# Layer-1 attention: denominator low-half work moved between engines in the common path, Pool loop split by window kind, single attention product form

A Trainium2 kernel in raw Bass, reviewed for correctness before it was run.

## The reference

~~~python
import numpy as np
import jax
import jax.numpy as jnp
def _softmax(x, axis=-1):
    return jax.nn.softmax(x, axis=axis)
def _gelu(x):
    return jax.nn.gelu(x, approximate=True)
def _silu(x):
    return jax.nn.silu(x)
def _sigmoid(x):
    return jax.nn.sigmoid(x)
def _layernorm(x, axis=-1, eps=1e-5):
    m = jnp.mean(x, axis=axis, keepdims=True)
    v = jnp.var(x, axis=axis, keepdims=True)
    return (x - m) / jnp.sqrt(v + eps)
def _scatter_add(tgt, idx, src, axis=0):
    return tgt.at[idx].add(src)
def _segment_sum(src, seg, n):
    return jax.ops.segment_sum(src, seg, n)
kernel_name = 'mk_adj_resnorm_d2_adj_128_08a8eb'
def setup_inputs(seed: int = 0):
    np.random.seed(seed)
    _w = jnp.asarray
    def _rec_inputs():
        import jax
        import jax.numpy as jnp
        _gk = jax.random.key(seed)
        x = -0.000929 + 1 * jax.random.normal(jax.random.fold_in(_gk, 1), (2708, 128), jnp.float32)
        _w = (1.0 + jnp.arange(2708, dtype=jnp.float32)) ** -0.5
        _w = _w / _w.mean()
        _pij = jnp.clip(0.00590842 * _w[:, None] * _w[None, :], 0.0, 1.0)
        _a = jax.random.uniform(jax.random.fold_in(_gk, 2), (2708, 2708)) < _pij
        _af = _a.astype(jnp.float32)
        adj = _af
        return x, adj
    x, adj = _rec_inputs()
    def _L0_gnn_setup():
        import jax, jax.numpy as jnp
        import numpy as np
        N, D = (8192, 128)
        EDGE_PROB = 0.005
        COS_EPS = 1e-08
        key = jax.random.key(seed)
        kx, ka = jax.random.split(key)
        x = jax.random.normal(kx, (N, D), dtype=jnp.float32)
        adj = (jax.random.uniform(ka, (N, N)) < EDGE_PROB).astype(jnp.float32)
        return {'t': jnp.float32(0.0), 'x': x, 'adj': adj, 'alpha': jnp.float32(0.5), 'beta': jnp.float32(1.0)}
    _L0_gnn_all = _L0_gnn_setup()
    _L0_gnn_in = {k: v for k, v in _L0_gnn_all.items() if k in ('t', 'alpha', 'beta', )}
    del _L0_gnn_all
    def _L1_gnn_setup():
        import jax, jax.numpy as jnp
        import numpy as np
        N_NODE = 4096
        N_FEA_IN = 128
        N_FEA_OUT = 128
        key = jax.random.key(seed)
        k_x, k_a, k_w, k_att = jax.random.split(key, 4)
        stdv_w = 1.0 / np.sqrt(N_FEA_OUT)
        stdv_a = 1.0 / np.sqrt(2 * N_FEA_OUT)
        X = jax.random.normal(k_x, (N_NODE, N_FEA_IN), dtype=jnp.float32)
        A = jax.random.uniform(k_a, (N_NODE, N_NODE), dtype=jnp.float32)
        W = jax.random.uniform(k_w, (N_FEA_IN, N_FEA_OUT), minval=-stdv_w, maxval=stdv_w, dtype=jnp.float32)
        a = jax.random.uniform(k_att, (1, 2 * N_FEA_OUT), minval=-stdv_a, maxval=stdv_a, dtype=jnp.float32)
        return {'X': X, 'A': A, 'W': W, 'a': a}
    _L1_gnn_all = _L1_gnn_setup()
    _L1_gnn_in = {k: v for k, v in _L1_gnn_all.items() if k in ('W', 'a', )}
    del _L1_gnn_all
    return {
        "x": x,
        "adj": adj,
        "L0_gnn_t": _L0_gnn_in["t"],
        "L0_gnn_alpha": _L0_gnn_in["alpha"],
        "L0_gnn_beta": _L0_gnn_in["beta"],
        "L1_gnn_W": _L1_gnn_in["W"],
        "L1_gnn_a": _L1_gnn_in["a"],
    }
def reference(x, adj, L0_gnn_t, L0_gnn_alpha, L0_gnn_beta, L1_gnn_W, L1_gnn_a):
    import jax
    import jax.numpy as jnp
    def _L0_gnn_ref(t, x, adj, alpha, beta):
        import jax, jax.numpy as jnp
        import numpy as np
        N, D = (8192, 128)
        EDGE_PROB = 0.005
        COS_EPS = 1e-08
        deg = jnp.clip(adj.sum(axis=1), 1.0)
        dis = deg ** (-0.5)
        adj_norm = dis[:, None] * adj * dis[None, :]
        diffusion = adj_norm @ x - x
        norms = jnp.maximum(jnp.linalg.norm(x, axis=-1), COS_EPS)
        sim = x @ x.T / (norms[:, None] * norms[None, :])
        attn = jax.nn.softmax(beta * sim * adj, axis=1)
        attn = jax.lax.stop_gradient(attn)
        return diffusion + jax.nn.sigmoid(alpha) * (attn @ x - x)
    def _L1_gnn_ref(X, A, W, a):
        import jax, jax.numpy as jnp
        import numpy as np
        N_NODE = 4096
        N_FEA_IN = 128
        N_FEA_OUT = 128
        XW = jnp.matmul(X, W)
        f = W.shape[1]
        s_col = jnp.matmul(XW, a[0, :f])
        s_row = jnp.matmul(XW, a[0, f:])
        Z1 = jax.nn.leaky_relu(s_row[:, None] + s_col[None, :], negative_slope=0.01)
        den = jnp.exp(Z1)
        num = jnp.matmul(A, den)
        att = jnp.where(num != 0, den / jnp.where(num != 0, num, 1.0), 0.0)
        H = jnp.matmul(A, jnp.matmul(att, XW))
        return H
    x = _layernorm(x + _L0_gnn_ref(L0_gnn_t, x, adj, L0_gnn_alpha, L0_gnn_beta), axis=-1)
    x = _layernorm(x + _L1_gnn_ref(x, adj, L1_gnn_W, L1_gnn_a), axis=-1)
    return x
_drawn_inputs = setup_inputs
def setup_inputs(seed=0):
    import zlib
    import numpy as np
    out = dict(_drawn_inputs(seed))
    spreads = {}
    factors = {}
    for name, (base, spread) in spreads.items():
        noise = np.random.default_rng([zlib.crc32(name.encode()), seed]).standard_normal(out[name].shape)
        drawn = base * np.exp(spread * noise) if base else spread * noise
        out[name] = jnp.asarray(drawn.astype(out[name].dtype))
    for name, factor in factors.items():
        out[name] = (out[name] * factor).astype(out[name].dtype)
    return out
~~~

## The kernel before

This version passed the check below.

Parts that the change does not touch are left out, as marked.

~~~python
from contextlib import ExitStack
import concourse.bass as bass
from concourse import mybir
P = 128
N = 2708
T = 22
NP = T * P
D = 128
LAST = N - (T - 1) * P
CH = [(c * 452, min(452, N - c * 452)) for c in range(6)]
NC = len(CH)
GRP = [(g * 4, min(4, T - g * 4)) for g in range(6)]
PAIR = [(2 * g, 2) for g in range(T // 2)]
SL = [(0, 6), (6, 6), (12, 6), (18, 4)]
UNITS = [(jt, c) for jt in range(T) for c in range(NC)]
NU = len(UNITS)
XS = 1024.0
SLOPE = 0.01
R1N = 11264
DEG = 456
EARLY = 11
HB = 5
RW = 452
LN_EXP_SET = 6
WN = 2
DS = WN + 1
EMPTY = -2.0 ** 30
MAGIC = 1.5 * 2.0 ** 23
NV5 = 5
TINY = 2.0 ** -64
EMAX = 80.0
NB = 4 * T
LOROWS = 96
BETA_PLAIN = 16.0
LN_EPS = 1e-5
COS_EPS = 1e-8
ALU = mybir.AluOpType
ACT = mybir.ActivationFunctionType
AX = mybir.AxisListType
# ... lines 40 to 45 left out
class Waiting:
# ... lines 47 to 49 left out
    def wait_ge(self, sem, value):
        if value > self.met.get(id(sem), 0):
            self.met[id(sem)] = value
            self.eng.wait_ge(sem, value)
    def covered(self):
        return dict(self.met)
    def only(self, met):
        self.met = dict(met)
class Chain:
# ... lines 59 to 67 left out
def adj_resnorm2_kernel(nc, x, adjT, alpha, beta, W, a, rowk, out):
    with ExitStack() as ctx:
        def sb(name, shape, dt=F32):
            return ctx.enter_context(nc.sbuf_tensor(name, shape, dt))
        def sem(name):
            return ctx.enter_context(nc.semaphore(name))
        AT = sb("AT", [P, T, NP], FP8)
        AW = sb("AW", [P, 3, WN, N], FP8)
        FR = sb("FR", [P, 4256])
        EM = sb("EM", [P, T * D // 2])
        R1 = sb("R1", [P, R1N])
        X = sb("X", [P, NP])
        AO = sb("AO", [P, NP])
        XN = sb("XN", [P, NP])
# ... lines 82 to 89 left out
        TL = sb("TL", [P, 2 * RW])
        XW2 = sb("XW2", [P, 4, 2, D], BF16)
        hb = ring[:, 0:HB, 0:D]
        U = sb("U", [P, P], BF16)
# ... lines 94 to 101 left out
        RF = ring[:, :, :].rearrange("p s w -> p (s w)")
# ... lines 103 to 109 left out
        PSALL = ctx.enter_context(nc.psum_tensor("PSALL", [P, 8, 512], F32))
# ... lines 111 to 115 left out
        AOT = R1[:, NP:2 * NP]
        ES = R1[:, 2 * NP:3 * NP]
# ... lines 118 to 154 left out
        NDEN = T + 2 * DS
        den_f = R1[:, DEN0:DEN0 + T * P]
        den_f3 = den_f.rearrange("p (t j) -> p t j", t=T)
        den_w = R1[:, DEN0:DEN0 + NDEN * P].rearrange("p (t j) -> p t j", t=NDEN)
        den_h = R1[:, DEN0:DEN0 + NDEN * P].bitcast(BF16).rearrange("p (t j c) -> p t j c", t=NDEN, c=2)
        RB1 = DEN0 + NDEN * P
        erb = R1[:, RB1:RB1 + N]
        emptied = EM[:, :].bitcast(BF16)
        sums = [FR[0:NB, q * RW:(q + 1) * RW] for q in range(3)]
        tab = R1[:, RB1 + N:RB1 + N + N // 2].bitcast(BF16)
        rest = RB1 + N + N // 2
        cb3 = cb.rearrange("p (t j) -> p t j", t=T)
        pairs = [RF[:, 0:2 * RW], RF[:, 2 * RW:4 * RW], FR[:, 1408:1408 + 2 * RW], RF[:, 4 * RW:6 * RW]]
        NZ = 4
        tL = [R1[:, rest:rest + 2 * RW], TL[:, :]]
        YT = R1[:, 0:NP]
        xpY = R1[:, 2 * NP:3 * NP].bitcast(FP16).rearrange("p (t c d) -> p t c d", t=T, c=2)
        bcol, sig, eal, mone = sm[:, 0:1], sm[:, 1:2], sm[:, 2:3], sm[:, 3:4]
        braw, araw = sm[:, 4:5], sm[:, 5:6]
        half, mhalf = sm[:, 7:8], sm[:, 8:9]
        tiny = sm[:, 9:10]
        mark = sm[0:1, 13:14]
        onec, colsum = sm[:, 15:16], sm[:, 11:12]
        pm, top = sm[:, 16:17], sm[0:1, 17:18]
        up_x, down_x, up_y, down_y = (sm[:, q:q + 1] for q in range(18, 22))
        sq, nrm, rn, deg, dis, rs, rrs, scol, srow, cs, _, _, l_w = (st[:, i, :] for i in range(13))
        selr = ring[:, 2, 0:P]
        onesb = RF[:, 2180:2180 + P // 2].bitcast(BF16)
        baseN, pcol = nrm, sm[:, 12:13]
        c99, isempty = rs, FR[:, 4216:4216 + T]
        negc = deg
        orow = ring[0:1, 5, 0:P]
        base = sq
        xx = AO3
        s_x, s_w = sem("s_x"), sem("s_w")
        s_AT = [sem(f"s_AT{i}") for i in range(T)]
        s_ATd, s_iota = sem("s_ATd"), sem("s_iota")
# ... lines 192 to 213 left out
        s_both, s_padr, s_lexp, s_thr, s_sU, s_eU, s_wU, s_whi, s_w88, s_blocks = (
            sem(n) for n in ("s_both", "s_padr", "s_lexp", "s_thr", "s_sU", "s_eU", "s_wU", "s_whi", "s_w88", "s_blocks"))
        s_cball, s_cbc, s_mask, s_count, s_win, s_tabs, s_pick, s_ebias, s_tabh, s_tab = (
            sem(n) for n in ("s_cball", "s_cbc", "s_mask", "s_count", "s_win", "s_tabs", "s_pick", "s_ebias",
                             "s_tabh", "s_tab"))
# ... lines 219 to 226 left out
        ATd = nc.dram_tensor("ATd", (NP, N // 2), BF16, kind="Internal").ap()
        XWd = nc.dram_tensor("XWd", (NP, D), F32, kind="Internal").ap()
# ... lines 229 to 231 left out
        V, S, G, TE = nc.vector, nc.scalar, nc.gpsimd, nc.tensor
        CONST, ID_OK, PC_OK = 14, 2, 4
        SMALL = [(Wt[:, :], W), (ac, a), (kc[:, :], rowk),
                 (braw, beta.broadcast_to([P, 1])), (araw, alpha.broadcast_to([P, 1]))]
        W_IN = 16 * len(SMALL)
        TAIL = 4
# ... lines 238 to 241 left out
        STEPS = [(kind, t) for t in range(T - 5) for kind in range(2)]
        STEPS += [(kind, t) for kind in (1, 0) for t in range(T - 5, T)]
        STEP = {s: n for n, s in enumerate(STEPS)}
        KEY = [(rcb[:, 0, :], srow), (rcb[:, 1, :], scol)]
        def less_no(n):
            return sum(1 + (t > 0) for _, t in STEPS[:n])
        def wide_of(v):
            (c0, _), (c1, w1) = CH[2 * (v % 3)], CH[2 * (v % 3) + 1]
            return c0, c1 + w1 - c0
        def z_of(v):
            return pairs[v % NZ][:, 0:wide_of(v)[1]]
        def halves_of(v):
            both = z_of(v).bitcast(BF16).rearrange("p (n c) -> p n c", c=2)
            return both[:, :, 1], both[:, :, 0]
        NV = NU // 2
        LAG = 3
        WIN = 5
        FIRST = 4
        out_bank = [(it + 6) % 8 for it in range(T)]
        OBANK, CBANK, EBANK = (6, 4), (2, 3, 4, 5, 0, 1), (4, 5, 7, 4, 5, 7)
        CORDER = (4, 5, 0, 1, 2, 3)
# ... lines 263 to 289 left out
        def _(eng):
# ... lines 291 to 322 left out
            gp.wait_ge(s_xh, 1)
            G.tensor_tensor(xl[:, 4:T, :], X3[:, 4:T, :], xh[:, 4:T, :], ALU.subtract).then_inc(s_xlrest, 1)
            def attention(shifted):
                if shifted:
# ... lines 327 to 356 left out
            for it in range(T):
# ... lines 358 to 370 left out
                gp.wait_ge(s_rstd, 2 * it + 2)
                G.tensor_scalar(AO3[0:m, it, :], hc[0:m, s, :], mean, rstd, ALU.subtract, ALU.mult).then_inc(s_x1, 1)
            gp.wait_ge(s_xw, len(PAIR))
            gp.wait_ge(s_rc, len(PAIR))
# ... lines 375 to 382 left out
            gp.wait_ge(s_ao, 12)
            def fetch_xw(t):
                G.indirect_dma_start(out=XWs[:, t, :], out_offset=None, in_=XWd,
                                     in_offset=bass.IndirectOffsetOnAxis(ap=idx[:, 1, t:t + 1], axis=0)
                                     ).then_inc(s_AT[t], 16)
            def fetch_rows(jt):
                gp.wait_ge(s_idxw, 1 if jt < FIRST else 2)
                if jt >= 3:
                    gp.wait_ge(s_num, 6 * (jt - 2))
                for q in range(WN):
                    G.indirect_dma_start(out=AW2[:, jt % 3, q, :], out_offset=None, in_=ATd,
                                         in_offset=bass.IndirectOffsetOnAxis(ap=idxw[:, q, jt:jt + 1], axis=0)
                                         ).then_inc(s_AW[jt % 3], 16)
            def split_xw(t):
                gp.wait_ge(s_AT[t], 32)
                if t >= 4:
                    gp.wait_ge(s_y, 3 * (t - 3))
                G.tensor_copy(XW2[:, t % 4, 1, :], XWs[:, t, :]).then_inc(s_xws, 1)
                gp.wait_ge(s_xws, 2 * t + 1)
                G.tensor_tensor(XW2[:, t % 4, 0, :], XWs[:, t, :], XW2[:, t % 4, 1, :], ALU.subtract).then_inc(s_xws, 1)
            gp.wait_ge(s_ATd, 32)
            gp.wait_ge(s_idxc, 1)
            for t in range(6):
                fetch_xw(t)
            for jt in range(2):
                fetch_rows(jt)
            for t in range(2):
                split_xw(t)
            for jt in range(2, T):
                if jt + 4 < T:
                    fetch_xw(jt + 4)
                split_xw(jt)
                fetch_rows(jt)
            gp.wait_ge(s_y, NV)
            gp.wait_ge(s_sub, NV)
            G.memset(YT[:, N:NP], 0.0).then_inc(s_pad, 1)
            for it in range(T):
                m = rows_of(it)
                h = hb[0:m, it % HB, :]
                mean, var, rstd = moments(it)
                gp.wait_ge(s_tail1, TAIL * it + 4)
                G.tensor_scalar(rstd, var, LN_EPS, None, ALU.add).then_inc(s_rstd1, 1)
                gp.wait_ge(s_rstd1, 2 * it + 1)
                G.tensor_tensor(rstd, rstd, mhalf[0:m, :], ALU.pow).then_inc(s_rstd1, 1)
                gp.wait_ge(s_rstd1, 2 * it + 2)
                G.tensor_scalar(h, h, mean, rstd, ALU.subtract, ALU.mult).then_inc(s_fin, 1)
        @block.scalar
        def _(eng):
# ... lines 431 to 444 left out
            def attention(shifted):
                for u, (jt, c) in enumerate(UNITS):
                    rows, w = rows_of(jt), CH[c][1]
                    z, fh = ring[0:rows, u % 6, 0:w], Fp[u % 6][0:rows, 0:w]
                    av.wait_ge(s_z, u + 1)
                    if shifted:
                        S.activation(z, z, ACT.Exp).then_inc(s_exp, 1)
                    else:
                        av.wait_ge(s_bcol, 1)
                        S.activation(z, z, ACT.Exp, scale=bcol[0:rows, :]).then_inc(s_exp, 1)
# ... lines 455 to 556 left out
            def den_exp(jt, wide):
                if not wide:
                    av.wait_ge(s_win, WIN)
                    reg["wide"] = eng.value_load(win[0:1, T + jt:T + jt + 1], min_val=0, max_val=1)
                met = av.covered()
                with eng.If(reg["wide"] == wide):
                    av.wait_ge(s_denz, 3 * (jt + 1))
                    s = T + jt % 2 * DS
                    part = den_w[:, 0:T, :] if wide else den_w[:, s:s + DS, :]
                    S.activation(part, part, ACT.Exp).then_inc(s_dene, 1)
                av.only(met)
            def sums_out(c):
# ... lines 569 to 586 left out
            def attention_exp(v):
                av.wait_ge(s_c99, 1)
                av.wait_ge(s_sub, v + 1)
                S.activation(z_of(v), z_of(v), ACT.Exp, bias=c99[:, v // 3:v // 3 + 1]).then_inc(s_att1, 1)
            def den_exp_small(jt):
                kind = eng.value_load(win[0:1, jt:jt + 1], min_val=0, max_val=2)
# ... lines 593 to 597 left out
                av.only(met)
                S.activation(den_w[:, s:s + 2, :], den_w[:, s:s + 2, :], ACT.Exp).then_inc(s_dene, 1)
            def layer1(general):
                for v in range(NV):
                    jt, cp = v // 3, v % 3
                    for q in range(2):
# ... lines 604 to 606 left out
                        av.wait_ge(s_const, CONST)
                        S.activation(tL[v % 2][:, q * RW:(q + 1) * RW], PSALL[:, 6 + q, 0:RW], ACT.Ln, bias=tiny).then_inc(s_ln, 1)
                    if v == 0:
                        table_high(3)
# ... lines 611 to 641 left out
        def _(eng):
# ... lines 643 to 661 left out
            def split_low(g):
                t0, nb = GRP[g]
                sl = slice(t0 * P, (t0 + nb) * P)
                dv.wait_ge(s_xnh, g + 1)
                V.tensor_tensor(xnl[:, sl], PSALL[:, g % 2, 0:nb * P], xnh[:, sl], ALU.subtract).then_inc(s_xnl, 1)
            for g, (t0, nb) in enumerate(GRP):
                V.tensor_tensor(AO3[:, t0:t0 + nb, :], X3[:, t0:t0 + nb, :],
# ... lines 669 to 672 left out
            dv.wait_ge(s_xh, 1)
            V.tensor_tensor(xl[:, 0:4, :], X3[:, 0:4, :], xh[:, 0:4, :], ALU.subtract).then_inc(s_xlfirst, 1)
            V.tensor_reduce(pm, nrm, AX.X, ALU.max).then_inc(s_pm, 1)
            scale_of(0, (PSALL[0:1, 5, 0:P], PSALL[:, 5, 0:1]), XS, up_x, down_x)
# ... lines 677 to 715 left out
            def attention(shifted):
# ... lines 717 to 719 left out
                for u in range(NU + 4):
                    if u < NU:
# ... lines 722 to 738 left out
                        if shifted:
                            V.scalar_tensor_tensor(z, PSALL[0:rows, b, 0:w], bcol[0:rows, :], A_,
                                                   ALU.mult, ALU.mult).then_inc(s_zraw, 1)
                            dv.wait_ge(s_zraw, u + 1)
                            V.tensor_tensor(z, z, Mb[0:rows, c0:c0 + w], ALU.subtract).then_inc(s_z, 1)
                        else:
                            V.tensor_tensor(z, PSALL[0:rows, b, 0:w], A_, ALU.mult).then_inc(s_z, 1)
                    if 0 <= u - 2 < NU:
# ... lines 747 to 750 left out
                        if shifted:
                            V.tensor_tensor(F[0:rows, RW:RW + w], z, F[0:rows, 0:w], ALU.subtract).then_inc(s_low, 1)
                        else:
                            V.scalar_tensor_tensor(F[0:rows, RW:RW + w], z, 1.0, F[0:rows, 0:w],
                                                   ALU.subtract, ALU.subtract).then_inc(s_low, 1)
                dv.wait_ge(s_gather, NU)
                dv.wait_ge(s_colsum, 1)
# ... lines 758 to 774 left out
            def split2(src, dst, up, step):
                V.tensor_scalar(dst[:, :, 0, :], src, up, None, ALU.mult).then_inc(s_xp, 1)
                dv.wait_ge(s_xp, step)
                V.scalar_tensor_tensor(dst[:, :, 1, :], src, up, dst[:, :, 0, :], ALU.mult, ALU.subtract).then_inc(s_xp, 1)
            dv.wait_ge(s_aotA, 3)
            dv.wait_ge(s_aotD, 3)
# ... lines 781 to 815 left out
            def attention_rows(g):
# ... lines 817 to 823 left out
                dv.wait_ge(s_xs, 4)
                V.tensor_tensor(sl, sl, X3[:, t0:t0 + nb, :], ALU.subtract).then_inc(s_ao, 1)
            def rank_steps(steps):
                for kind, t in steps:
# ... lines 828 to 944 left out
            dv.wait_ge(s_lexp, 2)
            V.tensor_tensor(lhl[:, 1, :], l_w, lhl[:, 0, :], ALU.subtract).then_inc(s_padr, 1)
            def per_node(row):
                return row.unsqueeze(2).broadcast_to([P, T, T])
# ... lines 949 to 952 left out
            dv.wait_ge(s_thr, 1)
            V.tensor_tensor(sU, per_node(srow), per_tile(above_all), ALU.subtract).then_inc(s_sU, 1)
            V.tensor_tensor(mLU[:, :, 0:T], per_node(srow), per_tile(below_all), ALU.is_le).then_inc(s_mask, 1)
            V.tensor_tensor(mLU[:, :, T:2 * T], per_node(srow), per_tile(above_all), ALU.is_gt).then_inc(s_mask, 1)
# ... lines 957 to 962 left out
            dv.wait_ge(s_whi, 1)
            V.tensor_tensor(w88[:, :, T:2 * T], wU, w88[:, :, 0:T], ALU.subtract).then_inc(s_w88, 1)
            rank_steps([(0, T - 2), (0, T - 1)])
            V.scalar_tensor_tensor(e_bias, above_all, is_u, own_tile, ALU.mult, ALU.add).then_inc(s_ebias, 1)
# ... lines 967 to 969 left out
            k = own.step(V.tensor_scalar(first_col, n_below, slot0, 1.0 / P, ALU.add, ALU.mult))
            V.tensor_scalar(nf, n_below, -1.0, float(N), ALU.mult, ALU.add).then_inc(s_win, 1)
            dv.wait_ge(s_dve2, k)
            k = own.step(V.tensor_scalar(first_col, first_col, MAGIC, None, ALU.add))
            dv.wait_ge(s_win, 1)
            V.tensor_tensor(nf, nf, n_above, ALU.subtract).then_inc(s_win, 1)
            dv.wait_ge(s_dve2, k)
            first_ok = own.step(V.tensor_scalar(first_col, first_col, -MAGIC, float(P), ALU.add, ALU.mult))
            dv.wait_ge(s_win, 2)
            k = own.step(V.tensor_scalar(kind_, nf, P + 0.5, None, ALU.is_gt))
            V.tensor_scalar(widef, nf, WN * P + 0.5, None, ALU.is_gt).then_inc(s_win, 1)
            dv.wait_ge(s_win, 3)
            dv.wait_ge(s_dve2, k)
            V.tensor_tensor(kind_, kind_, widef, ALU.add).then_inc(s_win, 1)
            k = own.step(V.tensor_reduce(any_wide, widef, AX.X, ALU.max))
            dv.wait_ge(s_win, 4)
            dv.wait_ge(s_dve2, k)
            V.tensor_copy(win[0:1, :], FR[0:1, 3840 + T:3841 + 3 * T]).then_inc(s_win, 1)
            V.memset(tabs[:, 0, 1, T - 1:T], 0.0).then_inc(s_tabs, 1)
            V.memset(tabs[:, 1, 1, T - 1:T], EMPTY).then_inc(s_tabs, 1)
# ... lines 990 to 1010 left out
            def window_rows(j0, j1, done):
                J = j1 - j0
# ... lines 1013 to 1018 left out
                dv.wait_ge(s_dve2, k)
                V.tensor_scalar(idxw[:, :, j0:j1], picked[:, 0:2, j0:j1], float(N), None, ALU.add).then_inc(s_idxw, 1)
                k = own.step(V.tensor_tensor(outside[:, :, j0:j1], picked[:, 2:4, j0:j1],
                                             above_all[:, j0:j1].unsqueeze(1).broadcast_to([P, WN, J]), ALU.is_gt))
                dv.wait_ge(s_dve2, k)
                V.scalar_tensor_tensor(Rw[:, :, j0:j1], outside[:, :, j0:j1], EMPTY, picked[:, 2:4, j0:j1],
                                       ALU.mult, ALU.add).then_inc(s_pick, 1)
                dv.wait_ge(s_pick, done - 1)
                V.tensor_scalar(r01w[:, :, j0:j1], Rw[:, :, j0:j1], SLOPE, None, ALU.mult).then_inc(s_pick, 1)
            where = {}
            kinds = {}
            def score(jt, q):
                s = T + jt % 2 * DS
                return V.tensor_scalar(den_w[:, s + 1 + q, :], cb3[:, jt, :], Rw[:, q, jt:jt + 1], r01w[:, q, jt:jt + 1],
                                       ALU.add, ALU.max)
            def half_of(jt, q):
                s = T + jt % 2 * DS
                return V.tensor_tensor(den_h[:, s + 1 + q, :, 0], den_w[:, s + 1 + q, :], den_h[:, s + 1 + q, :, 1], ALU.subtract)
            def small_scores(jt, usual):
                s = T + jt % 2 * DS
                if jt >= 2:
                    dv.wait_ge(s_num, 6 * (jt - 1))
                dv.wait_ge(s_pick, 2 if jt < FIRST else 4)
                if usual:
                    kinds[jt] = eng.value_load(win[0:1, jt:jt + 1], min_val=0, max_val=2)
                    met = dv.covered()
                    with eng.If(kinds[jt] == 1):
                        score(jt, 1)
                    dv.only(met)
                    score(jt, 0).then_inc(s_denz, 2)
                else:
                    for q in range(WN):
                        score(jt, q).then_inc(s_denz, 1)
                V.tensor_scalar(den_w[:, s, :], cb3[:, jt, :], e_bias[:, jt:jt + 1], e_cap, ALU.add, ALU.min).then_inc(s_denz, 1)
            def small_halves(jt, usual):
                s = T + jt % 2 * DS
                dv.wait_ge(s_dene, jt + 1)
                if usual:
                    met = dv.covered()
                    with eng.If(kinds[jt] == 1):
                        half_of(jt, 1)
                    dv.only(met)
                    half_of(jt, 0).then_inc(s_denb, 1)
                else:
                    V.tensor_tensor(den_h[:, s + 1:s + DS, :, 0], den_w[:, s + 1:s + DS, :], den_h[:, s + 1:s + DS, :, 1],
                                    ALU.subtract).then_inc(s_denb, 1)
                V.tensor_tensor(den_h[LOROWS:P, s, :, 1], den_w[LOROWS:P, s, :], den_h[LOROWS:P, s, :, 1],
                                ALU.subtract).then_inc(s_denb, 1)
            def den_scores(jt):
                dv.wait_ge(s_win, WIN)
                dv.wait_ge(s_pick, 2 if jt < FIRST else 4)
                dv.wait_ge(s_ebias, 1)
                dv.wait_ge(s_cbc, 6)
                where["wide"] = eng.value_load(win[0:1, T + jt:T + jt + 1], min_val=0, max_val=1)
                met = dv.covered()
                with eng.If(where["wide"] == 0):
                    small_scores(jt, False)
                dv.only(met)
            def den_halves(jt):
                met = dv.covered()
                with eng.If(where["wide"] == 0):
                    small_halves(jt, False)
                dv.only(met)
            def den_all(jt):
                met = dv.covered()
                with eng.If(where["wide"] == 1):
                    if jt:
                        dv.wait_ge(s_num, 6 * jt)
                    dv.wait_ge(s_cbc, 6)
                    dv.wait_ge(s_padr, 2)
                    V.tensor_tensor(den_f3, cb3[:, jt, :].unsqueeze(1).broadcast_to([P, T, P]),
                                    srow.unsqueeze(2).broadcast_to([P, T, P]), ALU.add).then_inc(s_denz, 1)
                    dv.wait_ge(s_denz, 3 * jt + 1)
                    V.tensor_tensor(den_f3, den_f3, r01n.unsqueeze(2).broadcast_to([P, T, P]), ALU.max).then_inc(s_denz, 2)
                    dv.wait_ge(s_dene, jt + 1)
                    V.tensor_tensor(den_h[:, 0:T, :, 0], den_f3, den_h[:, 0:T, :, 1], ALU.subtract).then_inc(s_denb, 2)
                dv.only(met)
            def table(c):
                c0, w = CH[c]
                dv.wait_ge(s_tabh, c + 1)
                V.scalar_tensor_tensor(tab[:, c0:c0 + w], tab[:, c0:c0 + w], tab_part, PSALL[:, c, 0:w],
# ... lines 1100 to 1102 left out
            table(0)
            table(1)
            den_halves(0)
            den_all(0)
            for c in range(3, NC):
                without_empty(c)
            def attention_scores(v):
                c0, w = wide_of(v)
                dv.wait_ge(s_negc, 1)
                dv.wait_ge(s_rbm, 6)
                dv.wait_ge(s_ln, 2 * v + 2)
                if v >= NZ:
                    dv.wait_ge(s_y, v - NZ + 1)
                V.scalar_tensor_tensor(z_of(v), rb[:, c0:c0 + w], negc[:, v // 3:v // 3 + 1], tL[v % 2][:, 0:w],
                                       ALU.max, ALU.subtract).then_inc(s_sub, 1)
            def attention_low(v, general):
                high, lower = halves_of(v)
                dv.wait_ge(s_att1, v + 1)
                if general or v % 3 != 1:
                    V.tensor_tensor(lower, z_of(v), high, ALU.subtract).then_inc(s_alo, 1)
                else:
                    met = dv.covered()
                    with eng.If(kinds[v // 3] == 1):
                        V.tensor_tensor(lower, z_of(v), high, ALU.subtract)
                    dv.only(met)
                    V.memset(mark, 0.0).then_inc(s_alo, 1)
            def layer1(general):
                kinds[0] = eng.value_load(win[0:1, 0:1], min_val=0, max_val=2)
                for v in range(NV):
                    jt, cp = v // 3, v % 3
                    attention_scores(v)
                    if v:
                        attention_low(v - 1, general)
                    if jt + 1 < T:
                        if general:
                            if cp == 0:
                                den_scores(jt + 1)
                            if cp == 1:
                                den_halves(jt + 1)
                            if cp == 2:
                                den_all(jt + 1)
                        else:
                            if cp == 0:
                                small_scores(jt + 1, True)
                            if cp == 1:
                                small_halves(jt + 1, True)
                    if v == 0:
                        table(3)
                        window_rows(FIRST, T, 4)
                    if v == 1:
                        table(4)
                        table(5)
                attention_low(NV - 1, general)
            table(2)
            where["any"] = eng.value_load(win[0:1, 2 * T:2 * T + 1], min_val=0, max_val=1)
            met, steps = dv.covered(), own.n
            with eng.If(where["any"] == 0):
                layer1(False)
            dv.only(met)
            own.n = steps
            with eng.Else():
                layer1(True)
            dv.only(met)
            dv.wait_ge(s_sub, NV)
            dv.wait_ge(s_erb, 1)
            for p in range(3):
                c0, w = wide_of(p)
                w1 = CH[2 * p + 1][1]
                dv.wait_ge(s_y, NV - 3 + p + 1)
                if w == 2 * RW:
                    V.tensor_tensor(YT[:, c0:c0 + w].rearrange("p (q w) -> p q w", q=2), PSALL[:, 2 * p:2 * p + 2, 0:RW],
                                    erb[:, c0:c0 + w].rearrange("p (q w) -> p q w", q=2), ALU.mult).then_inc(s_YTd, 2)
                else:
                    for c in (2 * p, 2 * p + 1):
                        c0, w = CH[c]
                        V.tensor_tensor(YT[:, c0:c0 + w], PSALL[:, c, 0:w], erb[:, c0:c0 + w], ALU.mult).then_inc(s_YTd, 1)
            V.memset(orow, 1.0)
# ... lines 1180 to 1187 left out
            for g, (t0, nb) in enumerate(GRP):
                dv.wait_ge(s_yhi, g + 1)
                V.scalar_tensor_tensor(xpY[:, t0:t0 + nb, 1, :], PSALL[:, g, 0:nb * P].rearrange("p (b d) -> p b d", b=nb), up_y,
                                       xpY[:, t0:t0 + nb, 0, :], ALU.mult, ALU.subtract).then_inc(s_ylo, 1)
            for it in range(T):
                m = rows_of(it)
# ... lines 1194 to 1206 left out
        def _(eng):
            pe = Waiting(eng)
            def scale_of(n, bank):
# ... lines 1210 to 1213 left out
                pe.wait_ge(s_const, CONST)
                TE.matmul(PSALL[:, bank, 0:1], orow, top, start=True, stop=True).then_inc(s_scale, 1)
            pe.wait_ge(s_const, CONST)
            pe.wait_ge(s_x, 16)
# ... lines 1218 to 1235 left out
            def maxima():
# ... lines 1237 to 1241 left out
                for t in range(T):
# ... lines 1243 to 1247 left out
                    TE.matmul(PSALL[:, 7, 0:cols], R1[0:cols, NP:NP + P], dg[0:cols, 0:cols],
                              start=True, stop=True).then_inc(s_maxT, 1)
                pe.wait_ge(s_maxz, 2 * NU + 3 * T)
            def attention(shifted):
# ... lines 1252 to 1353 left out
            pe.wait_ge(s_wE, 1)
            TE.matmul(PSALL[:, 4, 256:258], WTs, ac, start=True, stop=True).then_inc(s_wT, 1)
            for it in range(T):
                if it >= 4:
# ... lines 1358 to 1412 left out
            def empties(c):
# ... lines 1414 to 1416 left out
                pe.wait_ge(s_cbc, 6)
                pe.wait_ge(s_win, 2)
                if c >= 3:
                    pe.wait_ge(s_rbm, c - 2)
                TE.matmul(PSALL[:, EBANK[c], 0:w], onesb, emptied[:, c0:c0 + w], start=True, stop=True).then_inc(s_emptymm, 1)
            def both_parts(c):
                c0, w = CH[c]
                pe.wait_ge(s_sums, c + 1)
                pe.wait_ge(s_both, 4)
                TE.matmul(PSALL[:, c, 0:w], both[0:NB, :], sums[c % 3][:, 0:w], start=True, stop=True).then_inc(s_sel, 1)
            pe.wait_ge(s_xwc, len(PAIR))
            pe.wait_ge(s_key, len(PAIR))
# ... lines 1429 to 1431 left out
            pe.wait_ge(s_ncs, 1)
            TE.matmul(PSALL[:, 7, 0:T - 1], lasts[:, 0, :], ncs[:, 0:T - 1], start=True, stop=True).then_inc(s_ends, 1)
            TE.matmul(PSALL[:, 7, T - 1:T], lasts[:, 1, :], ncs[:, T - 1:T], start=True, stop=True).then_inc(s_ends, 1)
            TE.matmul(PSALL[:, 7, T:2 * T], selr, ncs, start=True, stop=True).then_inc(s_ends, 1)
            for g in CORDER:
                spread_c(g)
# ... lines 1438 to 1467 left out
            def table_sums(v):
                s = T + v // 3 % 2 * DS
                for h in range(2):
                    b, (c0, w) = 6 + h, CH[2 * (v % 3) + h]
                    TE.matmul(PSALL[:, b, 0:w], den_h[:, s, :, 1], tab[:, c0:c0 + w], start=False, stop=True).then_inc(s_num, 1)
            def wide_sums(v):
                for h in range(2):
                    b, (c0, w) = 6 + h, CH[2 * (v % 3) + h]
                    if v:
                        pe.wait_ge(s_ln, 2 * v - 1 + h)
                    for t in range(T):
                        for part in (1, 0):
                            m = TE.matmul(PSALL[:, b, 0:w], den_h[:, t, :, part], AT[:, t, c0:c0 + w],
                                          start=(t == 0 and part == 1), stop=(t == T - 1 and part == 0))
                    m.then_inc(s_num, 1)
            def tile_sums(v):
                small_sums(v, (0,))
                met = pe.covered()
                with eng.If(kinds[v // 3] == 1):
                    small_sums(v, (1,))
                pe.only(met)
                table_sums(v)
            def num(v, general):
                jt = v // 3
                if v % 3 == 0:
                    kinds[jt] = eng.value_load(win[0:1, jt:jt + 1], min_val=0, max_val=2)
                pe.wait_ge(s_denb, 2 * (jt + 1))
                pe.wait_ge(s_AW[jt % 3], 16 * WN * (jt // 3 + 1))
                pe.wait_ge(s_rbm, NC)
                pe.wait_ge(s_tab, min(2 * v + 2, NC))
                if general:
                    met = pe.covered()
                    with eng.If(kinds[jt] == 2):
                        wide_sums(v)
                    pe.only(met)
                    with eng.Else():
                        tile_sums(v)
                    pe.only(met)
                else:
                    tile_sums(v)
            def xw_full(p):
                jt = p // 3
                for q in range(2):
                    c = 2 * (p % 3) + q
                    m = TE.matmul(PSALL[:, c, 0:CH[c][1]], XWs[:, jt, :], z_of(p)[:, q * RW:q * RW + CH[c][1]],
                                  start=(jt == 0), stop=(jt == T - 1))
                m.then_inc(s_y, 1)
            def xw_halves(p):
                jt, high, lower = p // 3, *halves_of(p)
                for q in range(2):
                    c = 2 * (p % 3) + q
                    part_of = slice(q * RW, q * RW + CH[c][1])
                    for k, (part, att) in enumerate(((1, high), (1, lower), (0, high))):
                        m = TE.matmul(PSALL[:, c, 0:CH[c][1]], XW2[:, jt % 4, part, :], att[:, part_of],
                                      start=(jt == 0 and k == 0), stop=(jt == T - 1 and k == 2))
                m.then_inc(s_y, 1)
            def xw_product(p, general):
                jt = p // 3
                pe.wait_ge(s_alo, p + 1)
                pe.wait_ge(s_xws, 2 * (jt + 1))
                if general or p % 3 != 1:
                    xw_halves(p)
                else:
                    met = pe.covered()
                    with eng.If(kinds[jt] == 0):
                        xw_full(p)
                    pe.only(met)
                    with eng.If(kinds[jt] == 1):
                        xw_halves(p)
                    pe.only(met)
            def layer1(general):
                for v in range(NV + LAG):
                    if v == 2:
                        both_parts(5)
                    if v < NV:
                        num(v, general)
                    if v == 0:
                        both_parts(3)
                        block_sums(4)
                    if v == 1:
                        block_sums(5)
                        both_parts(4)
                    if v >= LAG:
                        xw_product(v - LAG, general)
            pe.wait_ge(s_win, WIN)
            reg["any"] = eng.value_load(win[0:1, 2 * T:2 * T + 1], min_val=0, max_val=1)
            met = pe.covered()
            with eng.If(reg["any"] == 0):
                layer1(False)
            pe.only(met)
            with eng.Else():
                layer1(True)
            pe.only(met)
            for g, (t0, nb) in enumerate(GRP):
                pe.wait_ge(s_YTd, min(NC, ((t0 + nb) * P - 1) // CH[0][1] + 1))
                if g == 5:
                    pe.wait_ge(s_pad, 2)
                for q in range(nb):
                    m = TE.transpose(PSALL[:, g, q * P:(q + 1) * P], YT[:, (t0 + q) * P:(t0 + q + 1) * P], ident[:, :])
                m.then_inc(s_YTT, 1)
            scale_of(1, 6)
            def output(it, jt):
                return TE.matmul(PSALL[:, out_bank[it], 0:2 * D], AT[:, jt, it * P:(it + 1) * P], xpY[:, jt, :, :].rearrange("p c d -> p (c d)"),
                                 start=(jt == 0), stop=(jt == T - 1))
            for g, (t0, nb) in enumerate(GRP):
# ... lines 1573 to 1584 left out
def kernel(x, adj, L0_gnn_t, L0_gnn_alpha, L0_gnn_beta, L1_gnn_W, L1_gnn_a):
    import numpy as np
    import concourse.bacc as bacc
    from concourse.bass_utils import run_bass_kernel_spmd as run
    nc = bacc.Bacc("TRN2", target_bir_lowering=False, num_devices=1)
    x, adj = np.asarray(x), np.asarray(adj)
    xr = np.zeros((NP, D), x.dtype)
# ... lines 1592 to 1609 left out
    args = [nc.dram_tensor(f"in_{k}", v.shape, mybir.dt.from_np(v.dtype), kind="ExternalInput").ap()
            for k, v in arrays.items()]
    args.append(nc.dram_tensor("out_0", (N, D), F32, kind="ExternalOutput").ap())
# ... lines 1613 to 1616 left out
~~~

## The change

The change takes load off the Vector engine in the second layer's main loop. When no tile has a wide window, GpSimd now computes the bf16 low halves of the gathered denominators, between its row fetches and the splitting of XW rows. The general path keeps all of this work on the Vector engine. The conditional full-precision form of the attention product is dropped, so every step uses the same three bf16 matmuls.

~~~diff
--- before.py
+++ after.py
@@ -172,9 +172,8 @@
         bcol, sig, eal, mone = sm[:, 0:1], sm[:, 1:2], sm[:, 2:3], sm[:, 3:4]
         braw, araw = sm[:, 4:5], sm[:, 5:6]
         half, mhalf = sm[:, 7:8], sm[:, 8:9]
         tiny = sm[:, 9:10]
-        mark = sm[0:1, 13:14]
         onec, colsum = sm[:, 15:16], sm[:, 11:12]
         pm, top = sm[:, 16:17], sm[0:1, 17:18]
         up_x, down_x, up_y, down_y = (sm[:, q:q + 1] for q in range(18, 22))
         sq, nrm, rn, deg, dis, rs, rrs, scol, srow, cs, _, _, l_w = (st[:, i, :] for i in range(13))
@@ -407,13 +406,39 @@
             for jt in range(2):
                 fetch_rows(jt)
             for t in range(2):
                 split_xw(t)
-            for jt in range(2, T):
-                if jt + 4 < T:
-                    fetch_xw(jt + 4)
-                split_xw(jt)
-                fetch_rows(jt)
+            def halves(jt):
+                s = T + jt % 2 * DS
+                kind = eng.value_load(win[0:1, jt:jt + 1], min_val=0, max_val=2)
+                gp.wait_ge(s_dene, jt + 1)
+                met = gp.covered()
+                with eng.If(kind == 1):
+                    G.tensor_tensor(den_h[:, s + 1:s + DS, :, 0], den_w[:, s + 1:s + DS, :], den_h[:, s + 1:s + DS, :, 1],
+                                    ALU.subtract).then_inc(s_denb, 1)
+                gp.only(met)
+                with eng.Else():
+                    G.tensor_tensor(den_h[:, s + 1, :, 0], den_w[:, s + 1, :], den_h[:, s + 1, :, 1], ALU.subtract).then_inc(s_denb, 1)
+                gp.only(met)
+            def layer1(general):
+                for jt in range(2, T):
+                    fetch_rows(jt)
+                    if not general:
+                        halves(jt - 1)
+                    if jt + 4 < T:
+                        fetch_xw(jt + 4)
+                    split_xw(jt)
+                if not general:
+                    halves(T - 1)
+            gp.wait_ge(s_win, WIN)
+            any_is_wide = eng.value_load(win[0:1, 2 * T:2 * T + 1], min_val=0, max_val=1)
+            met = gp.covered()
+            with eng.If(any_is_wide == 0):
+                layer1(False)
+            gp.only(met)
+            with eng.Else():
+                layer1(True)
+            gp.only(met)
             gp.wait_ge(s_y, NV)
             gp.wait_ge(s_sub, NV)
             G.memset(YT[:, N:NP], 0.0).then_inc(s_pad, 1)
             for it in range(T):
@@ -1030,11 +1055,8 @@
             def score(jt, q):
                 s = T + jt % 2 * DS
                 return V.tensor_scalar(den_w[:, s + 1 + q, :], cb3[:, jt, :], Rw[:, q, jt:jt + 1], r01w[:, q, jt:jt + 1],
                                        ALU.add, ALU.max)
-            def half_of(jt, q):
-                s = T + jt % 2 * DS
-                return V.tensor_tensor(den_h[:, s + 1 + q, :, 0], den_w[:, s + 1 + q, :], den_h[:, s + 1 + q, :, 1], ALU.subtract)
             def small_scores(jt, usual):
                 s = T + jt % 2 * DS
                 if jt >= 2:
                     dv.wait_ge(s_num, 6 * (jt - 1))
@@ -1049,20 +1071,17 @@
                 else:
                     for q in range(WN):
                         score(jt, q).then_inc(s_denz, 1)
                 V.tensor_scalar(den_w[:, s, :], cb3[:, jt, :], e_bias[:, jt:jt + 1], e_cap, ALU.add, ALU.min).then_inc(s_denz, 1)
-            def small_halves(jt, usual):
+            def small_halves(jt):
                 s = T + jt % 2 * DS
                 dv.wait_ge(s_dene, jt + 1)
-                if usual:
-                    met = dv.covered()
-                    with eng.If(kinds[jt] == 1):
-                        half_of(jt, 1)
-                    dv.only(met)
-                    half_of(jt, 0).then_inc(s_denb, 1)
-                else:
-                    V.tensor_tensor(den_h[:, s + 1:s + DS, :, 0], den_w[:, s + 1:s + DS, :], den_h[:, s + 1:s + DS, :, 1],
-                                    ALU.subtract).then_inc(s_denb, 1)
+                V.tensor_tensor(den_h[:, s + 1:s + DS, :, 0], den_w[:, s + 1:s + DS, :], den_h[:, s + 1:s + DS, :, 1],
+                                ALU.subtract).then_inc(s_denb, 1)
+                sums_half(jt)
+            def sums_half(jt):
+                s = T + jt % 2 * DS
+                dv.wait_ge(s_dene, jt + 1)
                 V.tensor_tensor(den_h[LOROWS:P, s, :, 1], den_w[LOROWS:P, s, :], den_h[LOROWS:P, s, :, 1],
                                 ALU.subtract).then_inc(s_denb, 1)
             def den_scores(jt):
                 dv.wait_ge(s_win, WIN)
@@ -1076,9 +1095,9 @@
                 dv.only(met)
             def den_halves(jt):
                 met = dv.covered()
                 with eng.If(where["wide"] == 0):
-                    small_halves(jt, False)
+                    small_halves(jt)
                 dv.only(met)
             def den_all(jt):
                 met = dv.covered()
                 with eng.If(where["wide"] == 1):
@@ -1114,26 +1133,18 @@
                 if v >= NZ:
                     dv.wait_ge(s_y, v - NZ + 1)
                 V.scalar_tensor_tensor(z_of(v), rb[:, c0:c0 + w], negc[:, v // 3:v // 3 + 1], tL[v % 2][:, 0:w],
                                        ALU.max, ALU.subtract).then_inc(s_sub, 1)
-            def attention_low(v, general):
+            def attention_low(v):
                 high, lower = halves_of(v)
                 dv.wait_ge(s_att1, v + 1)
-                if general or v % 3 != 1:
-                    V.tensor_tensor(lower, z_of(v), high, ALU.subtract).then_inc(s_alo, 1)
-                else:
-                    met = dv.covered()
-                    with eng.If(kinds[v // 3] == 1):
-                        V.tensor_tensor(lower, z_of(v), high, ALU.subtract)
-                    dv.only(met)
-                    V.memset(mark, 0.0).then_inc(s_alo, 1)
+                V.tensor_tensor(lower, z_of(v), high, ALU.subtract).then_inc(s_alo, 1)
             def layer1(general):
-                kinds[0] = eng.value_load(win[0:1, 0:1], min_val=0, max_val=2)
                 for v in range(NV):
                     jt, cp = v // 3, v % 3
                     attention_scores(v)
                     if v:
-                        attention_low(v - 1, general)
+                        attention_low(v - 1)
                     if jt + 1 < T:
                         if general:
                             if cp == 0:
                                 den_scores(jt + 1)
@@ -1143,17 +1154,15 @@
                                 den_all(jt + 1)
                         else:
                             if cp == 0:
                                 small_scores(jt + 1, True)
-                            if cp == 1:
-                                small_halves(jt + 1, True)
                     if v == 0:
                         table(3)
                         window_rows(FIRST, T, 4)
                     if v == 1:
                         table(4)
                         table(5)
-                attention_low(NV - 1, general)
+                attention_low(NV - 1)
             table(2)
             where["any"] = eng.value_load(win[0:1, 2 * T:2 * T + 1], min_val=0, max_val=1)
             met, steps = dv.covered(), own.n
             with eng.If(where["any"] == 0):
@@ -1504,38 +1513,19 @@
                         tile_sums(v)
                     pe.only(met)
                 else:
                     tile_sums(v)
-            def xw_full(p):
-                jt = p // 3
-                for q in range(2):
-                    c = 2 * (p % 3) + q
-                    m = TE.matmul(PSALL[:, c, 0:CH[c][1]], XWs[:, jt, :], z_of(p)[:, q * RW:q * RW + CH[c][1]],
-                                  start=(jt == 0), stop=(jt == T - 1))
-                m.then_inc(s_y, 1)
-            def xw_halves(p):
+            def xw_product(p):
                 jt, high, lower = p // 3, *halves_of(p)
+                pe.wait_ge(s_alo, p + 1)
+                pe.wait_ge(s_xws, 2 * (jt + 1))
                 for q in range(2):
                     c = 2 * (p % 3) + q
                     part_of = slice(q * RW, q * RW + CH[c][1])
                     for k, (part, att) in enumerate(((1, high), (1, lower), (0, high))):
                         m = TE.matmul(PSALL[:, c, 0:CH[c][1]], XW2[:, jt % 4, part, :], att[:, part_of],
                                       start=(jt == 0 and k == 0), stop=(jt == T - 1 and k == 2))
                 m.then_inc(s_y, 1)
-            def xw_product(p, general):
-                jt = p // 3
-                pe.wait_ge(s_alo, p + 1)
-                pe.wait_ge(s_xws, 2 * (jt + 1))
-                if general or p % 3 != 1:
-                    xw_halves(p)
-                else:
-                    met = pe.covered()
-                    with eng.If(kinds[jt] == 0):
-                        xw_full(p)
-                    pe.only(met)
-                    with eng.If(kinds[jt] == 1):
-                        xw_halves(p)
-                    pe.only(met)
             def layer1(general):
                 for v in range(NV + LAG):
                     if v == 2:
                         both_parts(5)
@@ -1547,9 +1537,9 @@
                     if v == 1:
                         block_sums(5)
                         both_parts(4)
                     if v >= LAG:
-                        xw_product(v - LAG, general)
+                        xw_product(v - LAG)
             pe.wait_ge(s_win, WIN)
             reg["any"] = eng.value_load(win[0:1, 2 * T:2 * T + 1], min_val=0, max_val=1)
             met = pe.covered()
             with eng.If(reg["any"] == 0):
~~~

## The check

The check is the build for the chip, then a run in the instruction-level simulator with its race detector on. The run must end, and the outputs must be finite and agree with the reference within bounds. The ways it can end:

A. it passes
B. a data race: two accesses to the same memory (SBUF, PSUM or DRAM) that nothing orders, a PSUM bank conflict among them
C. a semaphore race: a wait that different increments can meet, or an increment or clear that is not ordered with a wait and can change what the wait sees
D. deadlock or hang: instructions wait on each other for ever, whether the build finds the cycle, the simulator stops, or the run times out
E. NaN or inf turns up in an output or on the way
F. wrong values: finite, but they differ from the reference by more than the check allows
G. a read of memory that was never written or still holds another tile's data, or an access out of bounds
H. the build refuses the kernel: no space, an operand or instruction that the hardware rules do not allow, or a check of the builder such as low-precision accumulation
I. the chip stops the program with an error

## The review, before the run

**`s_denb`, the riskiest place.** PE gates every denominator product with `pe.wait_ge(s_denb, 2 * (jt + 1))`, so each tile must supply two increments.

- Before, in the usual path, `small_halves(jt + 1, True)` supplied both: `half_of(jt, 0).then_inc(s_denb, 1)` and the subtraction on `den_h[LOROWS:P, s, :, 1]`.
- After, tile 0 still gets two, from `den_halves(0)` through `small_halves(0)`, or from `den_all(0)` with `then_inc(s_denb, 2)`.
- For tiles 1 to 21 in `layer1(False)`, Pool's `halves(jt)` runs exactly one of its two branches, and each adds 1.
- The second increment sits in the new `sums_half`. Its only caller is `small_halves`, which only `den_halves` calls. The loop calls `den_halves` only under `if general:`. The usual branch now holds only `small_scores(jt + 1, True)`.

**Can a later increment cover the shortfall?**

- After Pool's `halves(1)`, `s_denb` is 3. PE's `num(3)`, with jt = 1, waits for 4.
- The next increment is `halves(2)`, which waits `s_dene >= 3`. That needs ACT's exponential of tile 2, which needs the Vector engine's `small_scores(2)`.
- In the Vector loop `small_scores(2)` comes at v = 3, after `attention_scores(3)`, which does `dv.wait_ge(s_ln, 2 * v + 2)`, that is 8.
- The Ln results for v = 3 come from the banks that `num(3)` fills.
- The cycle is PE on `s_denb`, Vector on `s_ln`, ACT on `s_num`/`s_denz`, Pool on `s_dene`. Nothing else increments `s_denb`, so the cycle does not break.

Without the wait, the result would also be wrong. `table_sums` reads `den_h[:, s, :, 1]`, and partitions 96 to 127 would hold the high part instead of the residue. PE never reaches that read for tile 1.

**Which branch runs.** `any_wide` is set only if some tile has more than 256 window rows (`WN * P + 0.5`). A tile holds 128 sorted columns, and the two score vectors should spread similarly, so the usual branch is expected. If the data forced `layer1(True)`, `small_halves` would still give two increments and the kernel could pass. This is the main uncertainty.

**Pool ordering.**
- `halves` reads `den_w` and `den_h` after `gp.wait_ge(s_dene, jt + 1)`, so ACT's exponential is ordered before it. PE reads after `s_denb`.
- Slot reuse in `small_scores` is held by `dv.wait_ge(s_num, 6 * (jt - 1))`.
- The in-place low-half write touches only its own element's word, as the Vector form did.
- For kind 0, slot s + 2 is not touched, and the usual PE path skips q = 1.

**Register loads on Pool.** `gp.wait_ge(s_win, WIN)` precedes every `value_load` of `win`. The `covered`/`only` bookkeeping around `If`/`Else` matches that on the other engines.

**Moved `fetch_rows`.** It now comes before `split_xw` and waits `s_num >= 6 * (jt - 2)`. `split_xw` waits `s_y >= 3 * (jt - 3)`. With LAG = 3 and two splits done beforehand, `xw_product(3)` needs `s_xws >= 4`, already supplied. This order adds no cycle of its own.

**Attention product.** `attention_low` always writes `lower` and increments `s_alo` once per v. `xw_product` waits `p + 1` and increments `s_y` once. The start and stop flags cover one group per bank across all jt. The numerics match the earlier general form.

**Mixed incrementers of `s_denb`.** Pool's first increment follows `small_scores(1)`. That follows `attention_scores(0)`, which needs PE to have passed its wait for 2. Tile 0's wait therefore cannot be met by Pool.

**Build.** `mark` and `half_of` have no visible remaining users. Operand shapes in `halves` match, and no PSUM operand reaches GpSimd.

The place deserving least trust is the usual branch of the Vector engine's `layer1`, where no call supplies the second increment for tiles 1 to 21.

A 4%, B 1%, C 2%, D 89%, E 0.5%, F 1.5%, G 0.5%, H 1%, I 0.5%.

Forecast: D

## The result

The version deadlocked.

~~~text
DeadlockException: Deadlock detected!
simulate(): machine quiescent with 13 timeline(s) still parked — deadlock:
  core 0 I-1012: parked on SemWait { wait: SyncWait { sync_type: semaphore, id: 229, ant_name: Some("s_dene"), wait_mode: sem_ge_imm, wait_value: Some(3), wait_reg: None }, receive_overhead_ns: 8 }
  core 0 I-105: parked on SemWait { wait: SyncWait { sync_type: semaphore, id: 255, ant_name: Some("s_fin"), wait_mode: sem_ge_imm, wait_value: Some(1), wait_reg: None }, receive_overhead_ns: 0 }
  core 0 I-16434: parked on SemWait { wait: SyncWait { sync_type: semaphore, id: 230, ant_name: Some("s_denb"), wait_mode: sem_ge_imm, wait_value: Some(4), wait_reg: None }, receive_overhead_ns: 12 }
  core 0 I-3747: parked on SemWait { wait: SyncWait { sync_type: semaphore, id: 231, ant_name: Some("s_num"), wait_mode: sem_ge_imm, wait_value: Some(7), wait_reg: None }, receive_overhead_ns: 8 }
  core 0 I-3749: parked on DeviceAcquire { device: Engine { engine: Activation, component: WAIT_STAGE }, role: OTHER, parts: DeviceParts { mask: 65535, mode: 0 } }
  core 0 I-3751: parked on DeviceAcquire { device: Engine { engine: Activation, component: WAIT_STAGE }, role: OTHER, parts: DeviceParts { mask: 65535, mode: 0 } }
  core 0 I-3753: parked on DeviceAcquire { device: Engine { engine: Activation, component: WAIT_STAGE }, role: OTHER, parts: DeviceParts { mask: 65535, mode: 0 } }
  core 0 I-3755: parked on DeviceAcquire { device: Engine { engine: Activation, component: WAIT_STAGE }, role: OTHER, parts: DeviceParts { mask: 65535, mode: 0 } }
  core 0 I-3757: parked on DeviceAcquire { device: Engine { engine: Activation, component: WAIT_STAGE }, role: OTHER, parts: DeviceParts { mask: 65535, mode: 0 } }
  core 0 I-3759: parked on DeviceAcquire { device: Engine { engine: Activation, component: WAIT_STAGE }, role: OTHER, parts: DeviceParts { mask: 65535, mode: 0 } }
  core 0 I-8958: parked on SemWait { wait: SyncWait { sync_type: semaphore, id: 232, ant_name: Some("s_ln"), wait_mode: sem_ge_imm, wait_value: Some(8), wait_reg: None }, receive_overhead_ns: 7 }
  core 0 I-8960: parked on DeviceAcquire { device: Engine { engine: DVE, component: WAIT_STAGE }, role: OTHER, parts: DeviceParts { mask: 65535, mode: 0 } }
  core 0 I-8963: parked on DeviceAcquire { device: Engine { engine: DVE, component: WAIT_STAGE }, role: OTHER, parts: DeviceParts { mask: 65535, mode: 0 } }
  Core 0: PL waits for ACT, ACT waits for PE, PE waits for PL.
  The program has branches, so an instruction said to be still to come may never run.
[cut]
~~~

## The repair

A later version passed the same check. Against the failing version:

~~~diff
--- before.py
+++ after.py
@@ -1149,18 +1149,20 @@
                             if cp == 0:
                                 den_scores(jt + 1)
                             if cp == 1:
                                 den_halves(jt + 1)
                             if cp == 2:
                                 den_all(jt + 1)
                         else:
                             if cp == 0:
                                 small_scores(jt + 1, True)
+                            if cp == 1:
+                                sums_half(jt + 1)
                     if v == 0:
                         table(3)
                         window_rows(FIRST, T, 4)
                     if v == 1:
                         table(4)
                         table(5)
                 attention_low(NV - 1)
             table(2)
             where["any"] = eng.value_load(win[0:1, 2 * T:2 * T + 1], min_val=0, max_val=1)
~~~

## Why

**The fault.** The tensor engine gates the denominator products of tile jt with `pe.wait_ge(s_denb, 2 * (jt + 1))`. Each tile must therefore bring two increments of `s_denb`.

Before the change, the usual path got both from `small_halves(jt + 1, True)` on the Vector engine. The change moved the first subtraction to Pool's `halves`, which adds 1. It put the second subtraction, on partitions 96 to 127, in a new function `sums_half`. It also removed these two lines from the usual branch of the Vector `layer1`:

- `if cp == 1:`
- `small_halves(jt + 1, True)`

Nothing took their place. The only caller of `sums_half` is `small_halves`. That is reached only through `den_halves`, which runs once for tile 0 and otherwise under `if general:`.

**The count.** Tile 0 adds 2 and Pool's `halves(1)` adds 1, so `s_denb` stands at 3. `num(3)`, the first step of tile 1, waits for 4, as the report shows. Over the whole loop the usual path can add 2 + 21 = 23, while the last tile waits for 44. The wait could not be met in full in any order.

**Positions when it stops, in code order.**

- The tensor engine is at the head of `num(3)`, before the products that raise `s_num`. Steps 0 to 2 raised `s_num` to 6.
- ScalarE is parked on `s_num` >= 7, the first increment of step 3. Six more Activation instructions are queued behind it.
- The Vector engine is at `attention_scores(3)`, on `s_ln` >= 2·3 + 2 = 8. `small_scores(2)` comes after it in the same trip, so tile 2 has no scores.
- Pool has passed `halves(1)` and `split_xw(2)`. It passed `fetch_rows(3)`, which needs `s_num` >= 6. It is now in `halves(2)`, on `s_dene` >= 3.

Vector waits for ScalarE's Ln, ScalarE for the tensor engine's products, and the tensor engine for `s_denb`. Pool waits for the exponentials of tile 2. Those need the scores that the Vector engine has not reached.

The tool says "PE waits for PL", most likely because Pool holds a later increment of `s_denb`. That one belongs to tile 2. The missing one is Vector's for tile 1, which no instruction of this branch carries, so the three-engine summary does not name the root.

In the code shown, Pool waits on `s_dene` only in `halves`, which only `layer1(False)` calls. The run was therefore in the usual branch. The wait on `s_fin` >= 1 comes from the end of the kernel and only follows from the stall.

**The repair.** It adds `if cp == 1:` and `sums_half(jt + 1)` to the usual branch. For tiles 1 to 21 this gives 21 increments, and 2 + 21 + 21 = 44 matches the last wait.

It cures the fault rather than silencing it. The added call also performs the subtraction on `den_h[LOROWS:P, s, :, 1]`, which `table_sums` reads, and its increment is attached to that write. Dropping the wait to one per tile would have let the products read the high part there instead of the residue (not run).

Two engines now share the count. Increments of tile 2 cannot stand in for tile 1: its exponentials follow `small_scores(2)`, which follows `attention_scores(3)`, which needs the products of `num(3)`.

The single attention product, the removal of `mark` and the new order of `fetch_rows` and `split_xw` are unchanged in the version that passed. They are not the cause.

**Not settled.** The ScalarE line that waits on `s_num`, and the order of ScalarE's work after it, are left out above. The general branch of the failing version was not run.

## On a chip

On a chip this would hang too, in the usual branch: the missing increment exists on no engine, and the engines synchronise only through semaphores. The Trainium skill, page "Debugging Trainium Hangs", lists an unsatisfiable set of semaphore waits as a cause of kernel hangs, and an execute that outlives its limit ends in `NRT_TIMEOUT` or status 1204. This rests on the skill's pages and the code; no chip run is shown.

## The review in hindsight

The review was right, and the deciding step was to look for callers rather than definitions: "Its only caller is `small_halves`, which only `den_halves` calls. The loop calls `den_halves` only under `if general:`." With two increments required per tile, that left `s_denb` at 3 against a wait for 4.

It then asked whether a later increment could cover the shortfall and predicted `s_ln` at 8, `s_dene` at 3 and `s_denb` at 4. All three appear in the report.

One spot was left open. It placed ScalarE on "`s_num`/`s_denz`" without choosing; the report shows `s_num` >= 7. Counting two `s_num` increments per step over steps 0 to 2 gives 6, which fits a wait for 7, but the ScalarE lines that decide between the two semaphores are left out of the printed code. This did not affect the forecast.

The usual branch was argued from how the data should spread. The report supports it, since Pool is waiting in `halves`.

## What to carry to other kernels

When work that fed one counting semaphore is split between two engines, add up the increments per trip for every branch and compare them with the last wait; here the sum was 23 against 44. For each new helper that carries an increment, list its callers in each branch, since a definition that nothing calls there supplies nothing. A deadlock summary may name as holder an engine whose pending increment belongs to a later trip, so look also for an increment that no instruction carries.
